# A change to a kernel

A Trainium2 kernel in raw Bass. Each change is traced through the code before it is run; then its result is given, and at the end why.

## The inputs

From the reference program:

~~~python
kernel_name = 'mk_xattn_ffn_d2_seqx_r4_824b05'
~~~

The reference program's inputs, by name, type and shape:

~~~text
x: float32 [16, 100, 256]
ctx_1024: float32 [16, 361, 256]
L0_xattn_Wq: float32 [256, 256]
L0_xattn_bq: float32 [256]
L0_xattn_Wk: float32 [256, 256]
L0_xattn_bk: float32 [256]
L0_xattn_Wv: float32 [256, 256]
L0_xattn_bv: float32 [256]
L0_xattn_Wo: float32 [256, 256]
L0_xattn_bo: float32 [256]
L0_ffn_gate_w: float32 [8, 256]
L0_ffn_expert_bias: float32 [8]
L0_ffn_w_up: float32 [8, 352, 256]
L0_ffn_w_down: float32 [8, 256, 352]
L0_ffn_shared_w_up: float32 [352, 256]
L0_ffn_shared_w_down: float32 [256, 352]
L1_xattn_W_q: float32 [256, 256]
L1_xattn_W_k: float32 [256, 256]
L1_xattn_W_v: float32 [256, 256]
L1_xattn_W_o: float32 [256, 256]
L1_ffn_weight: float32 [256, 256]
L1_ffn_bias: float32 [256]
~~~

## The kernel

This version passes the check below. Parts that the changes do not touch are left out, as marked.

~~~python
import concourse.bass as bass
from concourse import mybir
from contextlib import ExitStack
F32 = mybir.dt.float32
BF16 = mybir.dt.bfloat16
I32 = mybir.dt.int32
ALU = mybir.AluOpType
ACT = mybir.ActivationFunctionType
AX = mybir.AxisListType
BATCH, TOK, KEYS, DM = 16, 100, 361, 256
NH, HD = 16, 16
P = 128
KC = DM // P
HPC = P // HD
ROWS = NH * TOK
NT = -(-ROWS // P)
LAST_ROWS = ROWS - (NT - 1) * P
NG = -(-NT // 2)
KCH = [(c * P, min(P, KEYS - c * P)) for c in range(-(-KEYS // P))]
NKC = len(KCH)
KPAD = NKC * P
# ... lines 22 to 28 left out
NGR = NH // HPG
# ... lines 30 to 41 left out
BLK = 32
NB = DM // BLK
FP6_MAX = 7.5
ROUND_TO_GRID = 1.5 * 2.0 ** 20
GONE = -1.0e30
PICKED = 1.0e30
TICKS = 4 * NG
CG = 32
PER_Q = P // CG
SECOND = 4
# ... lines 52 to 56 left out
        self.off, self.par = off, off % 2
    def n(self, per_batch, more=0):
        return self.off * per_batch + more
class Step:
    def __init__(self, off):
        self.off = off
    def batch(self, lag):
# ... lines 64 to 83 stand in the diff
    def wait_full(self, eng, step, use):
        wait(eng, self.full, self.before(step, use) + 1)
    def wait_read(self, eng, step, use):
        wait(eng, self.free, self.before(step, use) + 1)
def attention_ffn_kernel(nc, a, out):
    with ExitStack() as ctx:
        def sb(name, shape, dt=F32):
            return ctx.enter_context(nc.sbuf_tensor(name, shape, dt))
        def sem(name):
            return ctx.enter_context(nc.semaphore(name))
# ... lines 94 to 99 left out
        ident = sb("ident_sb", [P, P])
# ... lines 101 to 103 left out
        minus_half = sb("minus_half", [P, 1])
# ... lines 105 to 113 left out
        mv = sb("mv", [TOK, 4, 2])
        rstd = sb("rstd", [TOK, 4])
        XN = [sb(f"XN{n}", [TOK, DM]) for n in range(4)]
# ... lines 117 to 130 left out
        WT = [sb(f"WT{n}", [P, KPAD]) for n in range(2)]
        E1 = [sb(f"E1_{n}", [P, KPAD]) for n in range(2)]
# ... lines 133 to 135 left out
        PT0, PT1 = sb("PT0", [P, NKC, ROWS]), sb("PT1", [P, NKC, ROWS])
# ... lines 137 to 142 left out
        X3 = sb("X3", [TOK, DM])
# ... lines 144 to 155 left out
        qs = sb("qs", [P, 3, 2 * NB])
        QW = [sb(f"QW{n}", [TOK, DM]) for n in range(4)]
        def pb(name):
            return ctx.enter_context(nc.psum_tensor(name, [P, 512], F32))
        S0 = [pb("S0a"), pb("S0b")]
        S1 = pb("S1")
        TB = pb("TB")
# ... lines 163 to 165 left out
        PA, PB = pb("PA"), pb("PB")
        early_loaded, wv0_loaded, late_loaded = sem("early_loaded"), sem("wv0_loaded"), sem("late_loaded")
        zeroed = sem("zeroed")
        x_loaded, ctx_loaded, ctx1_loaded, stored = sem("x_loaded"), sem("ctx_loaded"), sem("ctx1_loaded"), sem("stored")
        moe_staged, moe_cast = sem("moe_staged"), sem("moe_cast")
        wff_loaded, wff_scaled, wff_rounded, wff_binade = sem("wff_loaded"), sem("wff_scaled"), sem("wff_rounded"), sem("wff_binade")
        wff_y, wff_full, wff_ready = sem("wff_y"), sem("wff_full"), sem("wff_ready")
        dve_chain, gp_chain = sem("dve_chain"), sem("gp_chain")
        sp_settled = sem("sp_settled")
        pe_settled, dve_settled, gp_settled = sem("pe_settled"), sem("dve_settled"), sem("gp_settled")
        s0_full, v1_ready, s0_read, nb0_ready = sem("s0_full"), sem("v1_ready"), sem("s0_read"), sem("nb0_ready")
        r_ready, e0_ready, er_ready, w0_ready = sem("r_ready"), sem("e0_ready"), sem("er_ready"), sem("w0_ready")
        s1_full, nb1_ready, e1_ready = sem("s1_full"), sem("nb1_ready"), sem("e1_ready")
        c0_full, c1_full, cx0_ready, cx1_ready = sem("c0_full"), sem("c1_full"), sem("cx0_ready"), sem("cx1_ready")
        c_cleared = sem("c_cleared")
# ... lines 181 to 186 stand in the diff
        gates_ready = sem("gates_ready")
        xe0_ready, xe1_ready, hs_ready, h_ready = sem("xe0_ready"), sem("xe1_ready"), sem("hs_ready"), sem("h_ready")
        scale_ready, y_ready, binade_ready, xd_ready, x4_ready = sem("scale_ready"), sem("y_ready"), sem("binade_ready"), sem("xd_ready"), sem("x4_ready")
        LAST_AT = 2
        def pt0_of(k):
# ... lines 192 to 221 stand in the diff
        def rows_of(t):
            return LAST_ROWS if t == NT - 1 else P
        def quads_of(t):
            done = lambda u: (ROWS if u == NT - 1 else (u + 1) * P) // (PER_Q * TOK)
# ... lines 226 to 231 stand in the diff
            return NR - 1 if t == NT - 1 else t % (NR - 1)
        def r_of(t):
            return R[turn(t)]
# ... lines 235 to 241 stand in the diff
            return (b.par + t // 2) % 2 * 2 + t % 2
        EARLY_SP = [("wk0", W["wk0"]), ("ident", ident)]
        EARLY_ACT = [("wq0", W["wq0"]), ("bk0", bk0), ("groupmask", groupmask), ("bq0", bq0)]
        N_EARLY = len(EARLY_SP) + len(EARLY_ACT)
        LATE = [("wo0", W["wo0"]), ("wq1", W["wq1"]), ("wk1", W["wk1"]), ("wv1", W["wv1"]),
# ... lines 247 to 261 left out
        def on_grid(eng, link, linked, marks, bufs, n, cols, ready, ops):
            y, two_e, w, o = (x[:, :] for x in bufs)
            tt, ts = eng.tensor_tensor, eng.tensor_scalar
            for op in ops:
                if op:
                    linked(marks["grid"])
                if op == 0:
                    ins = ts(w, two_e, ROUND_TO_GRID, 1.0, ALU.mult, ALU.mult)
                if op == 1:
                    ins = tt(o, y, w, ALU.add)
                if op == 2:
                    ins = tt(o, o, w, ALU.subtract)
                if op == 3:
                    ins = tt(w, o, y, ALU.subtract)
                if op == 4:
                    ins = ts(two_e, two_e, 1.0 / 16, 1.0, ALU.mult, ALU.mult)
                if op == 5:
                    ins = tt(w, w, two_e, ALU.subtract)
                if op == 6:
                    ins = ts(w, w, 0.0, 2.0, ALU.is_ge, ALU.mult)
                if op == 7:
                    ins = tt(w, w, two_e, ALU.mult)
                if op == 8:
                    ins = tt(o, o, w, ALU.subtract)
                if op == 9:
                    scale = qs[0:n, 1, 0:cols // BLK].unsqueeze(2).to_broadcast([n, cols // BLK, BLK])
                    o3 = o.rearrange("p (b k) -> p b k", k=BLK)
                    tt(o3, o3, scale, ALU.mult).then_inc(ready, 1)
                else:
                    marks["grid"] = link(ins)
        block = ctx.enter_context(nc.Block())
        @block.sync
        def _(sp):
            def load(dst, name, s):
                src = a[name]
                if dst.shape[0] == P and len(dst.shape) == 3:
                    src = src.rearrange("(c p) n -> p c n", p=P)
# ... lines 299 to 301 left out
            def step(st):
                first = st.off
# ... lines 304 to 327 left out
                if first == 0:
                    for part in range(MOE_STAGES):
# ... lines 330 to 335 left out
                        else:
                            src = a["w_down"][es]
# ... lines 338 to 366 left out
        def _(pe):
# ... lines 368 to 387 left out
            def scores0(b, tiles):
                for t in tiles:
                    if t in (0, HALF):
                        pe.wait_ge(qb0_ready, b.n(KC, 2 if t else 1))
                    wait(pe, e0_ready, b.n(NT, t - 1))
                    wait(pe, s0_read, b.n(NT, t - 1))
                for t in tiles:
                    ps, K = S0[alt(b, t)], K0[b.par]
                    if t == NT - 1:
                        for c in range(KC):
                            last = mm(ps[0:LAST_ROWS, 0:KEYS], QL0[:, c, :], K[:, c, :], start=(c == 0), stop=(c == KC - 1))
                    else:
                        g, piece = place_of(t)
# ... lines 401 to 412 stand in the diff
                    for c, (_, kn) in enumerate(KCH):
                        for j, h in enumerate(heads[q]):
                            last = mm(C[j * CG:j * CG + VW, q * TOK:(q + 1) * TOK], V[b.par][0:kn, c, h, :],
                                      PT[0:kn, c, h * TOK:(h + 1) * TOK], start=(c == 0), stop=(c == NKC - 1))
                if t == NT - 1:
                    last.then_inc(full, 1)
# ... lines 419 to 423 left out
            def transposed(bank, ps, st, use, src, n=TOK):
                bank.wait_free(pe, st, use)
                for c in range(KC):
                    last = nc.tensor.transpose(ps[:, c * TOK:(c + 1) * TOK], src[:, c * P:(c + 1) * P], ident[0:n, 0:n])
                last.then_inc(bank.full, 1)
            def keys(bank, ps, st, use, w, m, cx):
                bank.wait_free(pe, st, use)
                return project(lambda c: cx[:, c, :], lambda c: W[w][:, c, m * P:(m + 1) * P], ps[:, 0:KEYS])
            def values(bank, ps, st, use, w, c, cx):
                bank.wait_free(pe, st, use)
                k0, kn = KCH[c]
                return project(lambda k: W[w][:, k, :], lambda k: cx[:, k, k0:k0 + kn], ps[0:kn, 0:DM])
            def transposes0(st, k):
                t, lag = pt0_of(k)
# ... lines 438 to 444 stand in the diff
                else:
                    (t, lag), s = pt0_of(k if k == LAST_AT else k - 1), st
                    b = st.batch(lag)
                if b:
                    if QUAD0_OF.get(t) == 0:
                        wait(pe, cx0_ready, b.n(1))
                        if not st.batch(1):
                            B.wait_read(pe, Step(st.off - 1), "v0_0")
                            B.wait_read(pe, Step(st.off - 1), "v0_2")
                            A.wait_read(pe, Step(st.off - 1), "v0_1")
                    T.wait_read(pe, s, ("pt0", t))
# ... lines 456 to 462 stand in the diff
            def second_weighted(st, b, t):
                if b:
                    if 0 in quads_of(t):
                        wait(pe, cx1_ready, b.n(1))
                        if st.batch(1):
                            pe.wait_ge(gates_ready, st.batch(1).n(1, 1))
                    if t == 0:
# ... lines 470 to 476 stand in the diff
                    pe.wait_ge(qb1_ready, b.n(KC, 2 if t else 1))
                    pe.wait_ge(k1_ready, b.n(KC, 2 if t else 1))
# ... lines 479 to 485 stand in the diff
            def expert_up(st, u):
                if u == 0:
                    A.wait_read(pe, st, "xeT0")
                    if st.off == 1:
                        pe.wait_ge(moe_cast, MOE_STAGES)
# ... lines 491 to 496 left out
                last.then_inc(A.full, 1)
            def expert_down(st, u):
                pe.wait_ge(h_ready, st.batch(1).n(len(UPS), u + 1))
# ... lines 500 to 503 left out
                if u == len(UPS) - 1:
                    last.then_inc(B.full, 1)
# ... lines 506 to 527 left out
            def work(st, k):
                prep, att0, mid, att1, tail = (st.batch(x) for x in (-1, 0, 1, 2, 3))
# ... lines 530 to 542 left out
                if prep and k == 5:
                    pe.wait_ge(ctx_loaded, prep.n(16, 16))
                    values(B, PB, st, "v0_0", "wv0", 0, ctxT).then_inc(B.full, 1)
                if mid:
                    if k == 5:
                        values(A, PA, st, "v1_0", "wv1", 0, ctxT1).then_inc(A.full, 1)
                        pe.wait_ge(cx0_ready, mid.n(1, 1))
                        transposed(B, PB, st, "cx0T", CX0[:, :, :].rearrange("p h d -> p (h d)"))
                    if k == 6:
                        B.wait_read(pe, st, "cx0T")
                        B.wait_free(pe, st, "out0")
                        project(lambda c: W["wo0"][:, c, :], lambda c: CXT0[:, c, :], PB[0:TOK, 0:DM]).then_inc(B.full, 1)
                        values(A, PA, st, "v1_1", "wv1", 1, ctxT1).then_inc(A.full, 1)
                    if k == 9:
                        pe.wait_ge(xn_ready[1], mid.n(1, 1))
                        transposed(A, PA, st, "xn1T", XN[1])
                    if k == 10:
                        A.wait_read(pe, st, "xn1T")
                        B.wait_free(pe, st, "gate")
                        project(lambda c: gate_w[:, c, :], lambda c: XNT[1][:, c, :], PB[0:TOK, 0:NE]).then_inc(B.full, 1)
                        A.wait_free(pe, st, "sh_up")
                        for h in range(NHC):
                            last = project(lambda c: XNT[1][:, c, :], lambda c: sw_up[:, c, h * P:(h + 1) * P], PA[:, h * TOK:(h + 1) * TOK])
                        last.then_inc(A.full, 1)
# ... lines 567 to 578 stand in the diff
                if prep:
                    if k == 8:
                        keys(A, PA, st, "k0a", "wk0", 0, ctxT).then_inc(A.full, 1)
                    if k == 13:
                        keys(A, PA, st, "k0b", "wk0", 1, ctxT).then_inc(A.full, 1)
                    if k == 11:
                        pe.wait_ge(xn_ready[0], prep.n(1, 1))
                        transposed(B, PB, st, "xn0T", XN[0])
                        values(A, PA, st, "v0_1", "wv0", 1, ctxT).then_inc(A.full, 1)
                    if k == 12:
                        queries0(st, prep)
                if mid:
                    if k in (15, 16):
                        half = k - 15
                        bank, ps = ((A, PA), (B, PB))[half]
# ... lines 594 to 601 left out
                        last.then_inc(bank.full, 1)
# ... lines 603 to 621 left out
                if tail:
# ... lines 623 to 625 left out
                    if k == 25:
                        B.wait_read(pe, st, "xqT")
                        B.wait_free(pe, st, "ff")
                        project(lambda c: w_ff_q[:, c, :], lambda c: XNT[3][:, c, :], PB[0:TOK, 0:DM]).then_inc(B.full, 1)
            def step(st):
                prep, att0, mid, att1, tail = (st.batch(x) for x in (-1, 0, 1, 2, 3))
# ... lines 632 to 640 left out
                for k in range(TICKS):
                    if k % 4 == 2:
                        if k // 4 == NG - 1:
                            if prep:
                                A.wait_read(pe, st, "k0a" if st.off == FIRST_STEP else "k0b")
                                scores0(prep, (0, 1))
                        elif att0:
                            t = 2 * (k // 4 + 1)
                            scores0(att0, range(t, min(t + 2, NT)))
                    if mid and k == FIRST_UP:
                        expert_up(st, 0)
                    work(st, k)
                    if k % 2 == 0 and k not in (LAST_AT, 4):
# ... lines 654 to 676 stand in the diff
        @block.scalar
        def _(act):
            def read(bank, st, use, pairs, func=ACT.Copy):
                bank.wait_full(act, st, use)
                for n, (dst, src, bias) in enumerate(pairs):
                    last = nc.scalar.activation(dst, src, func if bias is None else ACT.Identity, **({} if bias is None else {"bias": bias}))
                last.then_inc(bank.free, 1)
            def read_tokens(bank, ps, st, use, dst, bias=None):
                if bias is None:
                    read(bank, st, use, [(dst[:, :, :], ps[:, 0:KC * TOK].rearrange("p (c n) -> p c n", c=KC), None)])
                else:
                    read(bank, st, use, [(dst[:, c, :], ps[:, c * TOK:(c + 1) * TOK], bias[:, c:c + 1]) for c in range(KC)])
# ... lines 689 to 697 stand in the diff
                        dst = PT[:, :, :].rearrange("p c (g r) -> p c g r", g=NGR)[:, :, :, PIECES * P:GROWS]
                        src = src.rearrange("p c (g r) -> p c g r", g=NGR)
                    else:
                        g, piece = place_of(t)
                        dst = PT[:, :, g * GROWS + piece * P:g * GROWS + (piece + 1) * P]
                read(T, st, use, [(dst, src, None)])
            def exp_rest(b, t):
                n = rows_of(t)
                act.wait_ge(r_ready, b.n(NT, t + 1))
                wait(act, w0_ready, b.n(NT, t - 1))
                nc.scalar.activation(ER[alt(b, t)][0:n, :], r_of(t)[0:n, :], ACT.Exp, bias=nb0_of(t)).then_inc(er_ready, 1)
# ... lines 709 to 711 left out
            def hidden_units(st, u):
# ... lines 713 to 715 left out
                wait(act, h_ready, st.batch(1).n(len(UPS), max(u - 2, 0)))
# ... lines 717 to 729 left out
            def work(st, k):
# ... lines 731 to 733 left out
                prep, att0, mid, att1, tail = (st.batch(x) for x in (-1, 0, 1, 2, 3))
                hidden = lambda x: PA[:, 0:NHC * TOK].rearrange("p (c n) -> p c n", c=NHC)
                if mid:
                    if k == 0:
                        wait(act, k1_ready, mid.n(KC))
# ... lines 739 to 746 left out
                if mid:
# ... lines 748 to 754 left out
                    if k == 10:
                        wait(act, gates_ready, mid.n(1))
                        if tail:
                            act.wait_ge(cx1_ready, tail.n(1, 1))
                        B.wait_full(act, st, "gate")
# ... lines 760 to 771 stand in the diff
                        read(A, st, "k0a", [(K0[prep.par][:, 0, :], PA[:, 0:KEYS], bk0[:, 0:1])])
                    if k == 13:
                        read(A, st, "k0b", [(K0[prep.par][:, 1, :], PA[:, 0:KEYS], bk0[:, 1:2])])
                    if k == 11:
                        read_tokens(B, PB, st, "xn0T", XNT[0])
                        read_values(A, PA, st, "v0_1", V0[prep.par], 1)
                    if k == 12:
                        wait(act, qb0_ready, prep.n(KC))
                        read_tokens(A, PA, st, "q0", QT, bq0)
                if mid:
                    if k == FIRST_UP:
                        hidden_units(st, 0)
                    if k in (15, 16):
                        half = k - 15
                        bank, ps = ((A, PA), (B, PB))[half]
# ... lines 787 to 820 left out
                if st.off == 1 and k == 1:
                    act.wait_ge(wff_full, 1)
                    nc.scalar.activation(w_ff_q[:, :, :], S1[:, 0:KC * DM].rearrange("p (c n) -> p c n", c=KC), ACT.Copy).then_inc(wff_ready, 1)
            def exp_all(b, t):
# ... lines 825 to 827 left out
                wait(act, w0_ready, b.n(NT, t - 2 if t < 3 else t - 3))
                nc.scalar.activation(E[ebuf(b, t)][0:n, :], S0[q][0:n, 0:KEYS], ACT.Exp, bias=nb0_of(t)).then_inc(e0_ready, 1)
            def step(st):
                prep, att0, mid, att1, tail = (st.batch(x) for x in (-1, 0, 1, 2, 3))
                if st.off == 1:
                    act.wait_ge(late_loaded, 16 * N_LATE)
                for k in range(TICKS):
                    if k == 0 and mid:
                        exp_rest(mid, NT - 1)
                    if k >= 4 and k % 4 < 2 and att0:
                        exp_rest(att0, 2 * (k // 4 - 1) + k % 4)
                    if k % 4 == 1 and att0:
                        for t in range(k // 4 * 2, min(k // 4 * 2 + 2, NT)):
# ... lines 841 to 851 stand in the diff
            for name, dst in EARLY_ACT:
                src = a[name]
                if name == "wq0":
                    src = src.rearrange("(c p) n -> p c n", p=P)
                act.dma_start(dst[:], src).then_inc(early_loaded, 16)
# ... lines 857 to 862 left out
        def _(dve):
            chain = [0]
            def link(ins):
                chain[0] += 1
                ins.then_inc(dve_chain, 1)
                return chain[0]
            def linked(n):
                dve.wait_ge(dve_chain, n)
# ... lines 871 to 875 left out
            def layer_mv(n):
                linked(marks["s", n])
                nc.vector.bn_aggr(mv[:, n, :], stats[:, n, :]).then_inc(mv_ready[n], 1)
            def reciprocals(b, C, rec, ready, key):
                dve.wait_ge(ready, b.n(1, 1))
                marks[key] = link(nc.vector.reciprocal(rec[:, :], turned(C)[:, :, HD]))
            def normalise(C, CX, rec, ready, key):
                linked(marks[key])
                nc.vector.tensor_tensor(CX[:, :, :], turned(C)[:, :, 0:HD],
                                        rec[:, :].unsqueeze(2).to_broadcast([TOK, NH, HD]), ALU.mult).then_inc(ready, 1)
# ... lines 886 to 924 stand in the diff
                        dve.wait_ge(stored, tail.n(16, 16))
                        nc.vector.tensor_tensor(X4[tail.par][:, :], PB[0:TOK, 0:DM], X3[:, :], ALU.add).then_inc(B.free, 1)
                    if h == 55:
                        B.wait_read(dve, st, "ff")
                        dve.sem_inc(x4_ready, 1)
                if mid:
# ... lines 931 to 934 left out
                    if h == 13:
                        B.wait_full(dve, st, "out0")
                        dve.wait_ge(xb_ready, mid.n(1, 1))
                        nc.vector.tensor_tensor(X1[:, :], PB[0:TOK, 0:DM], X[mid.par][:, :], ALU.add).then_inc(B.free, 1)
# ... lines 939 to 944 left out
                    if h == 44:
                        B.wait_full(dve, st, "moe")
                        nc.vector.tensor_tensor(X2[mid.par][:, :], PB[0:TOK, 0:DM], X1[:, :], ALU.add).then_inc(B.free, 1)
# ... lines 948 to 950 left out
                    if h == 46:
                        layer_mv(2)
                if prep:
                    if h == 16:
                        dve.wait_ge(x_loaded, prep.n(16, 16))
# ... lines 956 to 962 stand in the diff
                    dve.wait_ge(s1_full, b1.n(NT, t + 1))
                    nc.vector.tensor_reduce(nb1[0:n, t:t + 1], s1_bank(b1, t)[0:n, 0:KEYS], AX.X, ALU.max, negate=True).then_inc(nb1_ready, 1)
                if st.off == 0:
                    if h == 2:
                        dve.wait_ge(wff_loaded, 16)
                        marks["w"] = link(nc.vector.tensor_reduce(qs[:, 0, :], WQW[0].rearrange("p (b k) -> p b k", k=BLK), AX.X, ALU.max,
                                                                  apply_absolute_value=True))
                    if h == 3:
                        linked(marks["w"])
                        marks["w"] = link(nc.vector.tensor_scalar(qs[:, 1, :], qs[:, 0, :], 1.0 / FP6_MAX, 1e-30, ALU.mult, ALU.max))
                    if h == 4:
                        linked(marks["w"])
                        nc.vector.reciprocal(qs[:, 2, :], qs[:, 1, :]).then_inc(wff_scaled, 1)
                    if h == 8:
                        dve.wait_ge(wff_y, 1)
                        marks["w"] = link(nc.vector.tensor_scalar(WQW[1].bitcast(I32), WQW[0].bitcast(I32), 0x7F800000, None, ALU.bitwise_and))
# ... lines 979 to 984 stand in the diff
                    return
                if q == 45:
                    B.wait_read(dve, st, "gate")
                    marks["g"] = link(nc.vector.tensor_scalar(gsc, gexp, 1.0, None, ALU.add))
                if q == 46:
                    linked(marks["g"])
                    marks["g"] = link(nc.vector.reciprocal(gsc, gsc))
# ... lines 992 to 1003 left out
                if q == 51:
                    linked(marks["g"])
                    wait(dve, xe1_ready, mid.n(1))
                    nc.vector.scalar_tensor_tensor(gates[:, :], gmark[:, 0:NE], 0.5 * PICKED, gsc, ALU.is_ge, ALU.mult).then_inc(gates_ready, 1)
            def step(st):
                b = st.batch(0)
                for g in range(NG):
                    tiles = [t for t in (2 * g, 2 * g + 1) if t < NT]
                    for r in range(TOPK_ROUNDS):
                        k = 4 * g + r
                        if b:
                            for t in tiles:
                                n, q = rows_of(t), alt(b, t)
                                src = S0[q][0:n, 0:KEYS] if r == 0 else r_of(t)[0:n, :]
# ... lines 1018 to 1026 left out
                                ins = nc.vector.max(out=V8[0:n, q, r, :], in_=src)
# ... lines 1028 to 1037 left out
                        if b:
                            for t in tiles:
                                n, q = rows_of(t), alt(b, t)
                                src = S0[q][0:n, 0:KEYS] if r == 0 else r_of(t)[0:n, :]
# ... lines 1042 to 1047 left out
                                ins = nc.vector.match_replace(out=r_of(t)[0:n, :], in_to_replace=V8[0:n, q, r, :], in_values=src, imm_value=GONE)
# ... lines 1049 to 1069 left out
        def _(gp):
            chain, marks = [0], {}
            def link(ins):
                chain[0] += 1
                ins.then_inc(gp_chain, 1)
                return chain[0]
            def linked(n):
                gp.wait_ge(gp_chain, n)
# ... lines 1078 to 1101 left out
            def scaled(dst, n, cols, src, ready):
                inv = qs[0:n, 2, 0:cols // BLK].unsqueeze(2).to_broadcast([n, cols // BLK, BLK])
# ... lines 1104 to 1111 left out
            def step(st):
                prep, att0, mid, att1, tail = (st.batch(x) for x in (-1, 0, 1, 2, 3))
                for k in range(TICKS):
# ... lines 1115 to 1132 left out
                    if mid:
# ... lines 1134 to 1141 left out
                        if k == 13:
                            gp.wait_ge(gates_ready, mid.n(1, 1))
# ... lines 1144 to 1147 left out
                        if k == 25:
                            wait(gp, s1_full, mid.n(NT, -NT))
                            linked(marks["k"])
                            for h in range(KC):
                                nc.gpsimd.tensor_tensor(K1[mid.par][:, h, :], KP[:, h, :], KS[:, h, :], ALU.add).then_inc(k1_ready, 1)
                        if k == 24:
                            layer_norm(mid, X2[mid.par][:, :], 2)
                    if att1:
                        if k == 1:
                            gp.wait_ge(q1_swapped, att1.n(32, 32))
                            c = rope_c[:, 0:TOK].unsqueeze(1).to_broadcast([P, KC, TOK])
                            s = rope_s[:, 0:TOK].unsqueeze(1).to_broadcast([P, KC, TOK])
                            link(nc.gpsimd.tensor_tensor(QR[:, 0], QR[:, 0], c, ALU.mult))
                            linked(link(nc.gpsimd.tensor_tensor(QR[:, 1], QR[:, 1], s, ALU.mult)))
                            marks["q"] = link(nc.gpsimd.tensor_tensor(QR[:, 0], QR[:, 0], QR[:, 1], ALU.add))
                        if k in (2, 3):
                            h = k - 2
                            wait(gp, s1_full, att1.n(NT, 0 if h else SEAM + 1 - NT))
# ... lines 1166 to 1177 stand in the diff
                            gp.wait_ge(binade_ready, tail.n(1, 1))
                            settle()
                        if k in GRID and att0:
                            on_grid(nc.gpsimd, link, linked, marks, QW, TOK, DM, xd_ready, GRID[k])
                    if prep:
                        if k == 9:
                            layer_norm(prep, X[prep.par][:, :], 0)
                        if st.off == FIRST_STEP and k == 14:
                            gp.wait_ge(early_loaded, 16 * N_EARLY)
                            nc.gpsimd.tensor_copy(ident16[:, :], ident[:, :])
                        if k in (14, 23):
                            h = (k - 14) // 9
                            A.wait_read(gp, st, "q0")
                            if att0:
                                gp.wait_ge(s0_full, att0.n(NT, (HALF, NT)[h]))
# ... lines 1193 to 1196 left out
                    if att0 and k == 15:
                        if st.off == 0:
                            gp.wait_ge(late_loaded, 16 * N_LATE)
                        gp.wait_ge(xn_ready[0], att0.n(1, 1))
                        nc.gpsimd.tensor_tensor(X[att0.par][:, :], X[att0.par][:, :], bo0[:, :], ALU.add).then_inc(xb_ready, 1)
# ... lines 1202 to 1223 left out
def _rope_tables():
    import numpy as np
    f = np.arange(0, HD, 2, dtype=np.float32) / np.float32(HD)
    inv = (np.float32(1.0) / np.power(np.float32(10000.0), f)).astype(np.float32)
# ... lines 1228 to 1236 left out
    last = p[:, None] // HD % HPG == PIECES
# ... lines 1238 to 1268 left out
~~~

## The check

Each version is built for the chip and then run in the instruction-level simulator with its race detector on. The run must end, and the outputs must be finite and agree with the reference within bounds. A version can fail by a data race, a semaphore race, a deadlock, NaN or inf, wrong values, a read of memory that it has not written, or a refusal by the build. The simulator fills memory that was never written with NaN and refuses most reads of bytes that still belong to an earlier tile.

## Change 1, to the kernel above

~~~diff
--- before.py
+++ after.py
@@ -64,20 +64,27 @@
         b = self.off - lag
         return Batch(b) if 0 <= b < BATCH else None
 FIRST_STEP, LAST_STEP = -1, 18
+def step_has(off, lag):
+    return 0 <= off - lag < BATCH
 def wait(eng, sem, value):
     if value > 0:
         eng.wait_ge(sem, value)
 class Bank:
     def __init__(self, full, free, plan, first=()):
-        self.full, self.free, self.plan, self.first = full, free, plan, [(u, -1) for u in first]
+        self.full, self.free, self.plan = full, free, plan
+        self.first = [(u, -1) for u in first]
+    def uses(self, step):
+        if callable(self.plan):
+            return self.plan(step)
+        return self.first if step.off == FIRST_STEP and self.first else self.plan
     def before(self, step, use):
         n = 0
         for j in range(FIRST_STEP, step.off):
-            n += sum(0 <= j - lag < BATCH for _, lag in self.plan)
-        for u, lag in (self.first if step.off == FIRST_STEP else self.plan):
+            n += sum(step_has(j, lag) for _, lag in (self.plan(Step(j)) if callable(self.plan) else self.plan))
+        for u, lag in self.uses(step):
             if u == use:
                 break
-            n += 0 <= step.off - lag < BATCH
+            n += step_has(step.off, lag)
         return n
     def wait_free(self, eng, step, use):
         wait(eng, self.free, self.before(step, use))
@@ -181,6 +188,7 @@
         ct0_ready, ct1_ready, c0_turned, c1_turned = sem("ct0_ready"), sem("ct1_ready"), sem("c0_turned"), sem("c1_turned")
         mv_ready = [sem(f"mv_ready{n}") for n in range(4)]
         xn_ready = [sem(f"xn_ready{n}") for n in range(4)]
+        rstd_ready = sem("rstd_ready")
         x1_ready, xb_ready, x3b_ready = sem("x1_ready"), sem("xb_ready"), sem("x3b_ready")
         qb0_ready, qb1_ready, k1_ready = sem("qb0_ready"), sem("qb1_ready"), sem("k1_ready")
         k1_swapped, q1_swapped = sem("k1_swapped"), sem("q1_swapped")
@@ -192,30 +200,40 @@
             if k == LAST_AT:
                 return (NT - 1, 1)
             return (k // 2 - 2, 0) if k % 2 and k > 3 else None
-        def second(k, first):
-            t, lag = (k - first) // 2, 2
-            if t < 0:
-                t, lag = t + TICKS // 2, 3
-            return (t, lag) if (k - first) % 2 == 0 and t < NT else None
-        def s1_of(k):
-            return second(k, SECOND)
-        def e1_of(k):
-            return second(k, SECOND + 1)
-        def pt1_of(k):
-            return second(k, SECOND + 2)
+        LATER = {6: 2, 7: 4, 8: 4, 9: 4, 10: 4, 11: 4, 12: 4}
+        def begins(b, t):
+            if b == BATCH - 2:
+                later = LATER.get(t, 0)
+            else:
+                later = 2 if b == BATCH - 1 else 0
+            return TICKS * (b + 2) + SECOND + 2 * t + later
+        TILE_AT = {begins(b, t): (t, b) for b in range(BATCH) for t in range(NT)}
+        def second(st, k, behind):
+            at = TILE_AT.get(TICKS * st.off + k - behind)
+            return (at[0], st.off - at[1]) if at else None
+        def s1_of(st, k):
+            return second(st, k, 0)
+        def e1_of(st, k):
+            return second(st, k, 1)
+        def pt1_of(st, k):
+            return second(st, k, 2)
         def alone(b):
             return b.off + 2 >= BATCH
-        plan_a, plan_b, plan_t = [], [], []
+        plan_a, plan_b = [], []
         plan_a += [("k1a", 1), ("v1_0", 1), ("v1_1", 1), ("cx1T", 3), ("k0a", -1), ("xn1T", 1), ("sh_up", 1), ("v0_1", -1), ("q0", -1),
                    ("k0b", -1), ("xeT0", 1)]
         plan_a += [(f"up{x}", 1) for x in range(len(UPS))] + [("xn2T", 1), ("q1", 1)]
         plan_b += [("k1b", 1), ("v0_0", -1), ("cx0T", 1), ("out0", 1), ("v0_2", -1), ("out1", 3), ("gate", 1), ("xn0T", -1), ("v1_2", 1), ("xeT1", 1),
                    ("moe", 1), ("xqT", 3), ("ff", 3)]
-        for k in range(TICKS):
-            if pt0_of(k):
-                plan_t.append((("pt0", pt0_of(k)[0]), pt0_of(k)[1]))
-            if pt1_of(k):
-                plan_t.append((("pt1", pt1_of(k)[0]), pt1_of(k)[1]))
+        def plan_t(step):
+            plan = []
+            for k in range(TICKS):
+                if pt0_of(k):
+                    plan.append((("pt0", pt0_of(k)[0]), pt0_of(k)[1]))
+                if pt1_of(step, k):
+                    t, lag = pt1_of(step, k)
+                    plan.append((("pt1", t, step.off - lag), lag))
+            return plan
         A = Bank(sem("bank_a_full"), sem("bank_a_read"), plan_a, ("k0a", "q0", "k0b", "v0_1"))
         B = Bank(sem("bank_b_full"), sem("bank_b_read"), plan_b, ("xn0T", "v0_0", "v0_2"))
         T = Bank(sem("bank_t_full"), sem("bank_t_read"), plan_t)
@@ -226,6 +244,8 @@
             return range(done(t - 1) if t else 0, done(t))
         def place_of(t):
             return 2 * (t // HALF) + t % 2, t % HALF // 2
+        def tail_shift(st):
+            return 4 if st.off > BATCH else 0
         def turned(C):
             return C[0:TOK, 0:NQ * P].rearrange("p (h d) -> p h d", h=NH)
         def turn(t):
@@ -235,7 +255,9 @@
         def nb0_of(t):
             return nb0[0:rows_of(t), turn(t):turn(t) + 1]
         def s1_bank(b, t):
-            return S0[0] if alone(b) and t % 2 else S1
+            return S0[0] if alone(b) and alt(b, t) else S1
+        def turn_bank(use, b, t):
+            return S0[1] if use == "pt1" and alone(b) and alt(b, t) else TB
         def alt(b, t):
             return (b.par + t) % 2
         def ebuf(b, t):
@@ -401,12 +423,16 @@
                         c, p0 = g // 2, g % 2 * GP
                         last = mm(ps[0:P, 0:KEYS], QB0[p0:p0 + GP, c, piece * P:(piece + 1) * P], K[p0:p0 + GP, c, :])
                     last.then_inc(s0_full, 1)
-            def transposes(st, use, src, n):
-                T.wait_free(pe, st, use)
+            def transposes(st, use, b, src, n):
+                ps = turn_bank(use[0], b, use[1])
+                if use[0] == "pt1" and alone(b) and (b.off, use[1]) != (BATCH - 2, 0):
+                    wait(pe, T.free, T.before(st, use) - 1)
+                else:
+                    T.wait_free(pe, st, use)
                 if n != P:
                     settle()
                 for c in range(NKC):
-                    last = nc.tensor.transpose(TB[:, c * P:c * P + n], src[0:n, c * P:(c + 1) * P], ident[0:n, 0:n])
+                    last = nc.tensor.transpose(ps[:, c * P:c * P + n], src[0:n, c * P:(c + 1) * P], ident[0:n, 0:n])
                 last.then_inc(T.full, 1)
             def weighted(b, t, C, PT, V, full, quads, heads):
                 for q in quads:
@@ -438,7 +464,7 @@
                 b = st.batch(lag)
                 if b:
                     pe.wait_ge(w0_ready, b.n(NT, t + 1))
-                    transposes(st, ("pt0", t), WT[alt(b, t)], rows_of(t))
+                    transposes(st, ("pt0", t), b, WT[alt(b, t)], rows_of(t))
             def weighted0(st, k):
                 if k == 0:
                     t, b, s = NT - 2, st.batch(1), Step(st.off - 1)
@@ -456,7 +482,7 @@
                     weighted(b, t, C0, PT0, V0, c0_full, [QUAD0_OF[t]] if t in QUAD0_OF else [], QUADS0)
             def weighted1(st, k):
                 for late in (0, 1):
-                    at = second(k, SECOND + 3 + late)
+                    at = second(st, k, 3 + late)
                     b = st.batch(at[1]) if at else None
                     if b and alone(b) == bool(late):
                         second_weighted(st, b, at[0])
@@ -470,7 +496,7 @@
                         if not st.batch(1):
                             A.wait_read(pe, Step(st.off - 1), "v1_0")
                             B.wait_read(pe, Step(st.off - 1), "v1_2")
-                    T.wait_read(pe, Step(b.off + 2 + (2 * t + SECOND + 2) // TICKS), ("pt1", t))
+                    T.wait_read(pe, Step((begins(b.off, t) + 2) // TICKS), ("pt1", t, b.off))
                     weighted(b, t, C1, PT1, V1, c1_full, quads_of(t), [range(q * PER_Q, (q + 1) * PER_Q) for q in range(NQ)])
             def scores1(st, b, t):
                 if t in (0, SEAM):
@@ -479,7 +505,7 @@
                 if not alone(b):
                     wait(pe, e1_ready, b.n(NT, t))
                 else:
-                    wait(pe, e1_ready, b.n(NT, max(t - 1, 0)))
+                    wait(pe, e1_ready, b.n(NT, t - 1 if (b.off, t) != (BATCH - 2, 0) else 0))
                     if t == 1:
                         pe.wait_ge(e0_ready, NT * BATCH)
                 scores(s1_bank(b, t), QB1, K1[b.par], t).then_inc(s1_full, 1)
@@ -567,12 +593,13 @@
                 if prep and k == 7:
                     values(B, PB, st, "v0_2", "wv0", 2, ctxT).then_inc(B.full, 1)
                 if tail:
-                    if k == 5:
+                    d = tail_shift(st)
+                    if k == 5 + d:
                         turn_back(tail, C1, CT1, ct1_ready, c1_turned)
-                    if k == 7:
+                    if k == 7 + d:
                         pe.wait_ge(cx1_ready, tail.n(1, 1))
                         transposed(A, PA, st, "cx1T", CX1[:, :, :].rearrange("p h d -> p (h d)"))
-                    if k == 8:
+                    if k == 8 + d:
                         A.wait_read(pe, st, "cx1T")
                         B.wait_free(pe, st, "out1")
                         project(lambda c: W["wo1"][:, c, :], lambda c: CXT1[:, c, :], PB[0:TOK, 0:DM]).then_inc(B.full, 1)
@@ -654,23 +681,23 @@
                         weighted0(st, k)
                     if mid and FIRST_UP <= k < FIRST_UP + len(UPS) - 1:
                         expert_up(st, k - FIRST_UP + 1)
-                    b1 = st.batch(s1_of(k)[1]) if s1_of(k) else None
+                    b1 = st.batch(s1_of(st, k)[1]) if s1_of(st, k) else None
                     if b1 and alone(b1):
-                        scores1(st, b1, s1_of(k)[0])
+                        scores1(st, b1, s1_of(st, k)[0])
                     if k % 2 == 0:
                         weighted1(st, k)
                     if pt0_of(k):
                         transposes0(st, k)
-                    if pt1_of(k) and st.batch(pt1_of(k)[1]):
-                        t, b = pt1_of(k)[0], st.batch(pt1_of(k)[1])
+                    if pt1_of(st, k) and st.batch(pt1_of(st, k)[1]):
+                        t, b = pt1_of(st, k)[0], st.batch(pt1_of(st, k)[1])
                         pe.wait_ge(e1_ready, b.n(NT, t + 1))
-                        transposes(st, ("pt1", t), E1[alt(b, t)], rows_of(t))
+                        transposes(st, ("pt1", t, b.off), b, E1[alt(b, t)], rows_of(t))
                     if k % 2 == 1:
                         weighted1(st, k)
                     if k == LAST_AT:
                         weighted0(st, k)
                     if b1 and not alone(b1):
-                        scores1(st, b1, s1_of(k)[0])
+                        scores1(st, b1, s1_of(st, k)[0])
             pe.wait_ge(zeroed, N_ZEROED)
             pe.wait_ge(c_cleared, 1)
             run_steps(pe, step)
@@ -689,9 +716,9 @@
             def read_values(bank, ps, st, use, V, c):
                 kn = KCH[c][1]
                 read(bank, st, use, [(V[0:kn, c, :, 0:HD], ps[0:kn, 0:DM].rearrange("p (h d) -> p h d", h=NH), None)])
-            def read_weights(st, use, PT, t):
+            def read_weights(st, use, b, PT, t):
                 n = rows_of(t)
-                src = TB[:, 0:KPAD].rearrange("p (c n) -> p c n", c=NKC)[:, :, 0:n]
+                src = turn_bank(use[0], b, t)[:, 0:KPAD].rearrange("p (c n) -> p c n", c=NKC)[:, :, 0:n]
                 dst = PT[:, :, t * P:t * P + n]
                 if PT is PT0:
                     if t == NT - 1:
@@ -760,12 +787,12 @@
                         nc.scalar.activation(gexp, PB[0:TOK, 0:NE], ACT.Exp, scale=-1.0).then_inc(B.free, 1)
                         wait(act, hs_ready, mid.n(1))
                         read(A, st, "sh_up", [(HS[:, :, :], hidden(0), None)], ACT.Relu)
-                if tail and k == 4:
+                if tail and k == 4 + tail_shift(st):
                     act.wait_ge(c1_full, tail.n(1, 1))
                     nc.scalar.activation(CT1[:, :, :].rearrange("p q n -> p (q n)"), C1[:, 0:NQ * TOK], ACT.Copy).then_inc(ct1_ready, 1)
                 if prep and k == 7:
                     read_values(B, PB, st, "v0_2", V0[prep.par], 2)
-                if tail and k == 7:
+                if tail and k == 7 + tail_shift(st):
                     read_tokens(A, PA, st, "cx1T", CXT1)
                 if prep:
                     if k == 8:
@@ -841,11 +868,11 @@
                             exp_all(att0, t)
                     work(st, k)
                     if pt0_of(k) and st.batch(pt0_of(k)[1]):
-                        read_weights(st, ("pt0", pt0_of(k)[0]), PT0, pt0_of(k)[0])
-                    if pt1_of(k) and st.batch(pt1_of(k)[1]):
-                        read_weights(st, ("pt1", pt1_of(k)[0]), PT1, pt1_of(k)[0])
-                    if e1_of(k) and st.batch(e1_of(k)[1]):
-                        t, b = e1_of(k)[0], st.batch(e1_of(k)[1])
+                        read_weights(st, ("pt0", pt0_of(k)[0]), st.batch(pt0_of(k)[1]), PT0, pt0_of(k)[0])
+                    if pt1_of(st, k) and st.batch(pt1_of(st, k)[1]):
+                        read_weights(st, ("pt1", pt1_of(st, k)[0], st.off - pt1_of(st, k)[1]), st.batch(pt1_of(st, k)[1]), PT1, pt1_of(st, k)[0])
+                    if e1_of(st, k) and st.batch(e1_of(st, k)[1]):
+                        t, b = e1_of(st, k)[0], st.batch(e1_of(st, k)[1])
                         n, q = rows_of(t), alt(b, t)
                         act.wait_ge(nb1_ready, b.n(NT, t + 1))
                         nc.scalar.activation(E1[q][0:n, 0:KEYS], s1_bank(b, t)[0:n, 0:KEYS], ACT.Exp, bias=nb1[0:n, t:t + 1]).then_inc(e1_ready, 1)
@@ -886,39 +913,48 @@
             def side(st, h):
                 prep, att0, mid, att1, tail = (st.batch(x) for x in (-1, 0, 1, 2, 3))
                 if tail:
-                    if h == 12:
+                    d = 2 * tail_shift(st)
+                    if h == 12 + d:
                         reciprocals(tail, C1, rec1, c1_turned, "r1")
-                    if h == 13:
+                    if h == 13 + d:
                         normalise(C1, CX1, rec1, cx1_ready, "r1")
-                    if h == 17:
+                    if h == 17 + d:
                         B.wait_full(dve, st, "out1")
                         nc.vector.tensor_tensor(X3[:, :], PB[0:TOK, 0:DM], X2[tail.par][:, :], ALU.add).then_inc(B.free, 1)
-                    if h == 18:
+                    if h == 18 + d:
                         B.wait_read(dve, st, "out1")
                         layer_stats(X3[:, :], 3)
-                    if h == 19:
+                    if h == 19 + d:
                         layer_mv(3)
-                    if h == 25:
+                    if h == 20 + d and st.off == LAST_STEP:
+                        dve.wait_ge(rstd_ready, 1)
+                        nc.vector.tensor_scalar(XN[3][:, :], X3[:, :], mv[:, 3, 0:1], rstd[:, 3:4], ALU.subtract, ALU.mult).then_inc(xn_ready[3], 1)
+                    if h == 25 + d:
                         dve.wait_ge(xn_ready[3], tail.n(1, 1))
                         marks["q"] = link(nc.vector.tensor_reduce(qs[0:TOK, 0, 0:NB], XN[3][:, :].rearrange("p (b k) -> p b k", k=BLK),
                                                                   AX.X, ALU.max, apply_absolute_value=True))
-                    if h == 26:
+                    if h == 26 + d:
                         linked(marks["q"])
                         marks["q"] = link(nc.vector.tensor_scalar(qs[0:TOK, 1, 0:NB], qs[0:TOK, 0, 0:NB], 1.0 / FP6_MAX, 1e-30, ALU.mult, ALU.max))
-                    if h == 27:
+                    if h == 27 + d:
                         linked(marks["q"])
                         nc.vector.reciprocal(qs[0:TOK, 2, 0:NB], qs[0:TOK, 1, 0:NB]).then_inc(scale_ready, 1)
-                    if h == 32:
+                    if h == 35 and st.off == LAST_STEP:
+                        dve.wait_ge(scale_ready, tail.n(1, 1))
+                        inv = qs[0:TOK, 2, 0:NB].unsqueeze(2).to_broadcast([TOK, NB, BLK])
+                        nc.vector.tensor_tensor(QW[0][:, :].rearrange("p (b k) -> p b k", k=BLK), XN[3][:, :].rearrange("p (b k) -> p b k", k=BLK),
+                                                inv, ALU.mult).then_inc(y_ready, 1)
+                    if h == 32 + d // 2:
                         dve.wait_ge(y_ready, tail.n(1, 1))
                         marks["q"] = link(nc.vector.tensor_scalar(QW[1][:, :].bitcast(I32), QW[0][:, :].bitcast(I32),
                                                                   0x7F800000, None, ALU.bitwise_and))
-                    if h == 34:
+                    if h == 34 + d // 2:
                         linked(marks["q"])
                         nc.vector.tensor_scalar(QW[1][:, :], QW[1][:, :], 1.0, None, ALU.max).then_inc(binade_ready, 1)
-                    if 36 <= h < 41 and not att0:
-                        if h == 36:
+                    if 40 <= h < 47 and not att0:
+                        if h == 40:
                             dve.wait_ge(binade_ready, tail.n(1, 1))
-                        on_grid(nc.vector, link, linked, marks, QW, TOK, DM, xd_ready, range(2 * (h - 36), 2 * (h - 35)))
+                        joined_grid(h - 40)
                     if h == 54:
                         B.wait_full(dve, st, "ff")
                         dve.wait_ge(x3b_ready, tail.n(1, 1))
@@ -956,7 +992,7 @@
                         layer_stats(X[prep.par][:, :], 0)
                     if h == 17:
                         layer_mv(0)
-                at = e1_of(h // 2) if h % 2 else None
+                at = e1_of(st, h // 2) if h % 2 else None
                 b1 = st.batch(at[1]) if at else None
                 if b1:
                     t, n = at[0], rows_of(at[0])
@@ -979,6 +1015,29 @@
                     if h == 9:
                         linked(marks["w"])
                         nc.vector.tensor_scalar(WQW[1], WQW[1], 1.0, None, ALU.max).then_inc(wff_binade, 1)
+            def joined_grid(op):
+                y, two_e, w, o = (x[:, :] for x in QW)
+                tt, stt = nc.vector.tensor_tensor, nc.vector.scalar_tensor_tensor
+                if op:
+                    linked(marks["grid"])
+                if op == 0:
+                    ins = stt(w, two_e, ROUND_TO_GRID, y, ALU.mult, ALU.add)
+                if op == 1:
+                    ins = stt(o, two_e, -ROUND_TO_GRID, w, ALU.mult, ALU.add)
+                if op == 2:
+                    ins = tt(w, o, y, ALU.subtract)
+                if op == 3:
+                    ins = stt(w, two_e, -1.0 / 16, w, ALU.mult, ALU.add)
+                if op == 4:
+                    ins = stt(w, w, 0.0, two_e, ALU.is_ge, ALU.mult)
+                if op == 5:
+                    ins = stt(o, w, -1.0 / 8, o, ALU.mult, ALU.add)
+                if op == 6:
+                    scale = qs[0:TOK, 1, 0:NB].unsqueeze(2).to_broadcast([TOK, NB, BLK])
+                    o3 = o.rearrange("p (b k) -> p b k", k=BLK)
+                    tt(o3, o3, scale, ALU.mult).then_inc(xd_ready, 1)
+                else:
+                    marks["grid"] = link(ins)
             def gating(st, q):
                 mid = st.batch(1)
                 if not mid:
@@ -1166,12 +1225,17 @@
                             linked(marks["q"])
                             by_head(QB1, h, QR[:, 0, h, :], qb1_ready)
                     if tail:
-                        if k == 10:
+                        d = tail_shift(st)
+                        if k == 10 + d and st.off == LAST_STEP:
+                            gp.wait_ge(mv_ready[3], tail.n(1, 1))
+                            linked(link(nc.gpsimd.tensor_scalar(rstd[:, 3:4], mv[:, 3, 1:2], 1e-5, None, ALU.add)))
+                            nc.gpsimd.tensor_tensor(rstd[:, 3:4], rstd[:, 3:4], minus_half[0:TOK, :], ALU.pow).then_inc(rstd_ready, 1)
+                        if k == 10 + d and st.off != LAST_STEP:
                             layer_norm(tail, X3[:, :], 3)
-                        if k == 14:
+                        if k == 14 + d and st.off != LAST_STEP:
                             gp.wait_ge(scale_ready, tail.n(1, 1))
                             scaled(QW[0], TOK, DM, XN[3][:, :], y_ready)
-                        if k == 15:
+                        if k == 15 + d:
                             gp.wait_ge(xn_ready[3], tail.n(1, 1))
                             nc.gpsimd.tensor_tensor(X3[:, :], X3[:, :], bff[:, :], ALU.add).then_inc(x3b_ready, 1)
                         if k == 17 and att0:
~~~

### Trace

1. The diff, in order.
 - Bank: `plan` may be callable, with `step_has` and `uses`; this touches the counts of A, B and T.
 - New semaphore `rstd_ready`.
 - `LATER`, `begins`, `TILE_AT`: tick times of second-attention tiles. `plan_t` becomes a per-step function and pt1 uses are named `("pt1", t, b)`.
 - `tail_shift`: 4 ticks for steps 17 and 18.
 - `s1_bank` alternates by `alt`; `turn_bank` sends odd-alt pt1 tiles of batches 14 and 15 to S0[1].
 - PE: relaxed `T.free` wait, new `T.wait_read` step, new `e1_ready` count, shifted tail.
 - ACT: `read_weights` source, shifted tail reads.
 - DVE: shifted tail, last-step layer norm and scaling, `joined_grid` at h 40 to 46.
 - GP: shifted tail, last-step `rstd` only.

2. Constants: ROWS = 1600, NT = 13, LAST_ROWS = 64, NG = 7, TICKS = 28. `alone` holds for batches 14 and 15.

3. Tile times. Batch 13 t=12 begins at step 16 k=0. Batch 14, on step 16's ticks: t0..t5 at 4..14, t6 at 18, t7 at 22, then 24, 26, and 28, 30, 32, which are step 17 k=0, 2, 4. Batch 15: 34 + 2t, so t0 at step 17 k=6 and t12 at 58, step 18 k=2. Do two tiles share a tick, which would make the `TILE_AT` dict drop one? All are distinct and increasing, so none is lost.

4. Does `before` agree with issue order? `plan_t` appends pt0 and then pt1 in each tick; PE and ACT do the same. At step 16 k=2, pt0 t12 of batch 15 precedes pt1 t12 of batch 13 on both engines. `step_has(j, lag)` with lag = off − b counts exactly the real tiles. `T.wait_read(pe, Step((begins(b.off, t) + 2) // TICKS)` names the step of pt1: for batch 14 t12, 34 // 28 = 1, giving step 17 k=6. The counts match.

5. Is `T.before(st, use) - 1` enough? It allows one unread use. Batch 14 t0 (TB) waits fully, clearing batch 13 t12. t1 goes to S0[1], t2 to TB after t0 is read, and so on. At the seam, batch 14 t12 has alt 0 (TB), and batch 15 t0 has alt (1+0)%2 = 1 (S0[1]), after t11's read. No pt0 comes after step 16 k=2. Alternation is unbroken, so two uses back is always the same bank and is already read.

6. Is S0[1] free of first-attention readers at its first transpose (batch 14 t1, step 16 k=8)? At k=6, `pe.wait_ge(e0_ready, NT * BATCH)` covers every ACT exponential. DVE's round-0 reads for batch 15 t12 precede `r_ready`, then `er_ready`, then `w0_ready`; PE waited `w0_ready` at 208 for pt0 t12 at k=2. ScalarE and VectorE queues are strict FIFO by the Trainium skill, and each increment fires on completion. Closed. KPAD = 384 columns fit the bank.

7. Score banks. Batch 14 alternates S1, S0[0], ... with t12 in S1; batch 15 t0 goes to S0[0], t1 to S1. The wait `t - 1` for batch 15 t0 gives 15·13 − 1 = 194, that is batch 14 through t11, the previous S0[0] user. t1 waits 195, covering t12 in S1. Batch 14 t0 keeps 182, all of batch 13. `e1` follows `nb1`, so DVE's read is covered too.

8. E1 reuse: ACT writes E1 for tile t at begins+1, after reading pt1 t−1 in an earlier tick. That read waited on `T.full`, so PE has finished with E1 of t−2.

9. PT1 and C1. Batch 14 t12 is weighted at tick 36, step 17 k=8. On even ticks `weighted1` precedes the pt1 transpose, so ACT's overwrite of PT1 for batch 15 t0 follows through `T.full`. Quads complete at t = 3, 6, 9, 12. Batch 15's first C1 write is for t3 at 40+4, step 17 k=16, behind `wait(pe, cx1_ready, b.n(1))`, met by the normalise at h=21.

10. Shifted tail in step 17: could it block in a circle? ACT k=8 waits `c1_full`, which PE gives at k=8. Before that PE needs `e1_ready` 195 (ACT k=5) and the read of t12 (ACT k=6). PE turns back at k=9, DVE works at h=20, 21, PE transposes at k=11, ACT reads at k=11, PE projects at k=12, DVE adds at h=25. Step 18: t12 is weighted at k=6, ahead of k=8. The A and B plans hold only tail uses in these steps, in the same order.

11. GP at step 17 k=3 waits `s1_full` 195, given by PE at k=4. PE's printed waits up to there need nothing from GP's later ticks. QB1 for batch 15 is first needed at k=6, which the 2-tick delay leaves room for.

12. Grid arithmetic. Old: o = (y + R·e) − R·e; d = o − y − e/16; o −= 2·(d ≥ 0)·e/16. New op 3 forms d with `-1.0 / 16`, op 4 gives (d ≥ 0)·e, op 5 subtracts e/8. e is a power of two, so the products are exact. The argument order matches the existing `gates` instruction. Each op waits on the link of the previous one. `two_e` is no longer changed, and the next step rewrites it.

13. Grid timing: `xd_ready` comes at h=46. The xqT lines are left out. The next printed consumer, the ff projection, is at k=25. DVE needs no `s1_full` from after PE k=20 until h=47, so a PE wait from k=21 on, behind the `moe` fill of step 16, cannot form a circle.

14. Last step, layer norm. DVE h=27 raises `mv_ready[3]` to 16. GP k=14 waits it, writes `rstd[:,3:4]`, links, takes the power and raises `rstd_ready`. DVE h=28 waits for 1, so `mv` and `rstd` are both complete. Does the old reader of XN[3] clash? GP's step-17 `scaled` raised `y_ready`, which DVE waited on. GP's X3 add at k=19 waits `xn_ready[3]` ≥ 16, raised by the instruction that reads X3.

15. Can mixed producers meet a wait wrongly? `xn_ready[3]` and `y_ready` get 15 increments from GP, all waited on by DVE in step 17, before DVE's sixteenth. GP's `scaled` and `layer_norm` are skipped by `st.off != LAST_STEP`. At h=35 the reciprocal comes first in the code, then `scale_ready` ≥ 16 is waited on, then QW[0] is written; h=36 waits `y_ready` 16. In step 17, GP k=18 scales after h=35, and DVE waits at h=36. In step 16, d=0 keeps 32 and 34. All ordered.

16. Weighing: no fault found. The riskiest new access is the transpose into S0[1] with a relaxed wait; `pe.wait_ge(e0_ready, NT * BATCH)` with `T.before(st, use) - 1` closes it. The unseen xqT lines leave a small doubt. The forecast is that the version passes.

Verdict before the run: it passes the check (chance of passing: 85 in 100).

### Result

The version passed the check. It also gave the right result on a Trainium2 chip.

## Why change 1 passed

A near version failed with a data race:

~~~text
PsumBankConflict: PSUM bank conflict (core 0): PE WRITE(TB) and the earlier Activation READ(TB) both use PSUM bank 3, partitions 0-31, and nothing orders them: the earlier instruction is Activation instruction #1685 and engine PE is only synchronized with Activation instructions through #1684.
Prior Instruction I-13163 : ACT Activation wait:S[bank_t_full]>=400 out=[dt.float32@PT1_set+1152:[[4800, 128], [1600, 3], [1, 128]]] in=[dt.float32@TB_set:[[512, 128], [1, 384]], 0, 1, 0] func=ActivationFunctionType.Copy  update:S[bank_t_read]++1
[cut]
~~~

From that version to this one:

~~~diff
--- before.py
+++ after.py
@@ -232,5 +232,6 @@
                     plan.append((("pt0", pt0_of(k)[0]), pt0_of(k)[1]))
                 if pt1_of(step, k):
-                    plan.append((("pt1", pt1_of(step, k)[0]), pt1_of(step, k)[1]))
+                    t, lag = pt1_of(step, k)
+                    plan.append((("pt1", t, step.off - lag), lag))
             return plan
         A = Bank(sem("bank_a_full"), sem("bank_a_read"), plan_a, ("k0a", "q0", "k0b", "v0_1"))
@@ -496,5 +497,5 @@
                             A.wait_read(pe, Step(st.off - 1), "v1_0")
                             B.wait_read(pe, Step(st.off - 1), "v1_2")
-                    T.wait_read(pe, Step((begins(b.off, t) + 2) // TICKS), ("pt1", t))
+                    T.wait_read(pe, Step((begins(b.off, t) + 2) // TICKS), ("pt1", t, b.off))
                     weighted(b, t, C1, PT1, V1, c1_full, quads_of(t), [range(q * PER_Q, (q + 1) * PER_Q) for q in range(NQ)])
             def scores1(st, b, t):
@@ -691,5 +692,5 @@
                         t, b = pt1_of(st, k)[0], st.batch(pt1_of(st, k)[1])
                         pe.wait_ge(e1_ready, b.n(NT, t + 1))
-                        transposes(st, ("pt1", t), b, E1[alt(b, t)], rows_of(t))
+                        transposes(st, ("pt1", t, b.off), b, E1[alt(b, t)], rows_of(t))
                     if k % 2 == 1:
                         weighted1(st, k)
@@ -870,5 +871,5 @@
                         read_weights(st, ("pt0", pt0_of(k)[0]), st.batch(pt0_of(k)[1]), PT0, pt0_of(k)[0])
                     if pt1_of(st, k) and st.batch(pt1_of(st, k)[1]):
-                        read_weights(st, ("pt1", pt1_of(st, k)[0]), st.batch(pt1_of(st, k)[1]), PT1, pt1_of(st, k)[0])
+                        read_weights(st, ("pt1", pt1_of(st, k)[0], st.off - pt1_of(st, k)[1]), st.batch(pt1_of(st, k)[1]), PT1, pt1_of(st, k)[0])
                     if e1_of(st, k) and st.batch(e1_of(st, k)[1]):
                         t, b = e1_of(st, k)[0], st.batch(e1_of(st, k)[1])
~~~

The easiest break is a use name that occurs twice in one step, because `before` stops at the first match (`if u == use: break`). Step 17 has such a pair: tile 9 of batch 14 is transposed at k=0 and tile 9 of batch 15 at k=26. The line that keeps them apart is `plan.append((("pt1", t, step.off - lag), lag))`, with the same batch number in the transpose, the read and `T.wait_read`.

Through step 16 the T bank has 208 pt0 uses and 182 + 9 pt1 uses, 399 in all. Batch 14's tile 9 therefore waits for 400, and batch 15's for 399 + 13 + 1 = 413. Under the bare name `("pt1", t)` both get 400.

The message shows this: `PT1_set+1152` is 9·128, tile 9, and the source is TB. Batch 14's tile 9 has alt 1 and reads S0[1], so the instruction with `S[bank_t_full]>=400` on TB is batch 15's, reading without its own transpose. The conflicting PE write is likely that transpose, which the message does not name. PE's free wait also fell, to 398 instead of 411. The counting rule comes from the code; that unordered accesses by two engines to one bank and quadrant conflict comes from the message and the Trainium skill's PSUM page.

The trace in hindsight. The forecast was right. Step 4 decided it, with `step_has(j, lag)` counts and the wait for batch 14's tile 12, but it did not ask whether a use name repeats within a step. Tile 9 does in step 17, so the purpose of the batch number stayed unexamined, and the last step placed the greatest risk in the S0[1] transpose instead. Steps 5 to 7 recount correctly: 208, 194, 195 and 182 hold, and the two-uses-back alternation is sound once counts are distinct. Step 13 rested on left-out xqT lines; the pass settles that doubt for the simulator, and the correct chip result agrees.

To carry over. When a schedule change lets tiles of two batches share one step, check that every use name looked up by first match is unique within that step, and recount the waits for each repeated tile number.
